# A change to a kernel

A Trainium2 kernel in raw Bass. Each change is traced through the code before it is run; then its result is given, and at the end why.

## The inputs

From the reference program:

~~~python
kernel_name = 'mk_macaron_d1_jaxref_r8_3975e0'
_drawn_inputs = setup_inputs
def setup_inputs(seed: int=0):
    np.random.seed(seed)
    _w = jnp.asarray
    def _L0_attn_setup():
        import jax, jax.numpy as jnp
        import numpy as np
        HEADS = 16
        KV_HEADS = 4
        DIM_HEAD = 128
        DIM = 256
        ROPE_BASE = 10000.0
        def rotate_half(t):
            t1, t2 = jnp.split(t, 2, axis=-1)
            return jnp.concatenate((-t2, t1), axis=-1)
        def apply_rotary(t, cos, sin):
            return t * cos + rotate_half(t) * sin
        key = jax.random.key(seed)
        ks = jax.random.split(key, 6)
        b, n = (4, 128)
        s = 1.0 / np.sqrt(DIM)
        x = jax.random.normal(ks[0], (b, n, DIM), dtype=jnp.float32)
        Wq = jax.random.normal(ks[1], (DIM, HEADS * DIM_HEAD), dtype=jnp.float32) * s
        Wk = jax.random.normal(ks[2], (DIM, KV_HEADS * DIM_HEAD), dtype=jnp.float32) * s
        Wv = jax.random.normal(ks[3], (DIM, KV_HEADS * DIM_HEAD), dtype=jnp.float32) * s
        Wo = jax.random.normal(ks[4], (HEADS * DIM_HEAD, DIM), dtype=jnp.float32) * s
        head_scale = 1.0 + 0.02 * jax.random.normal(ks[5], (1, HEADS, 1, 1), dtype=jnp.float32)
        return {'x': x, 'Wq': Wq, 'Wk': Wk, 'Wv': Wv, 'Wo': Wo, 'head_scale': head_scale}
    _L0_attn_in = _L0_attn_setup()
    def _L0_ffn_setup():
        import jax, jax.numpy as jnp
        import numpy as np
        D_MODEL = 256
        D_EXPERT = 1024
        EPS = 1e-08
        def ternary_quant(w):
            scale = jnp.mean(jnp.abs(w)) + EPS
            q = jnp.clip(jnp.round(w / scale), -1.0, 1.0) * scale
            return w + jax.lax.stop_gradient(q - w)
        key = jax.random.key(seed)
        k_x, k_up, k_gate, k_down = jax.random.split(key, 4)
        std_in = 1.0 / np.sqrt(D_MODEL)
        std_exp = 1.0 / np.sqrt(D_EXPERT)
        return {'x': jax.random.normal(k_x, (4, 256, D_MODEL), dtype=jnp.float32), 'W_up': jax.random.normal(k_up, (D_EXPERT, D_MODEL), dtype=jnp.float32) * std_in, 'W_gate': jax.random.normal(k_gate, (D_EXPERT, D_MODEL), dtype=jnp.float32) * std_in, 'W_down': jax.random.normal(k_down, (D_MODEL, D_EXPERT), dtype=jnp.float32) * std_exp}
    _L0_ffn_in = _L0_ffn_setup()
    _d = {'L0_attn_x': _L0_attn_in['x'], 'L0_attn_Wq': _L0_attn_in['Wq'], 'L0_attn_Wk': _L0_attn_in['Wk'], 'L0_attn_Wv': _L0_attn_in['Wv'], 'L0_attn_Wo': _L0_attn_in['Wo'], 'L0_attn_head_scale': _L0_attn_in['head_scale'], 'L0_ffn_W_up': _L0_ffn_in['W_up'], 'L0_ffn_W_gate': _L0_ffn_in['W_gate'], 'L0_ffn_W_down': _L0_ffn_in['W_down']}
    _x0 = _d['L0_attn_x']
    _d['L0_attn_x'] = jax.random.normal(jax.random.fold_in(jax.random.key(seed), 1), (16, 256, 256), dtype=_x0.dtype)
    del _x0
    return _d
def setup_inputs(seed=0):
    import zlib
    import numpy as np
    out = dict(_drawn_inputs(seed))
    spreads = {}
    factors = {}
    for name, (base, spread) in spreads.items():
        noise = np.random.default_rng([zlib.crc32(name.encode()), seed]).standard_normal(out[name].shape)
        drawn = base * np.exp(spread * noise) if base else spread * noise
        out[name] = jnp.asarray(drawn.astype(out[name].dtype))
    for name, factor in factors.items():
        out[name] = (out[name] * factor).astype(out[name].dtype)
    return out
~~~

## The kernel

This version passes the check below. Parts that the changes do not touch are left out, as marked.

~~~python
from contextlib import ExitStack
import numpy as np
import concourse.bass as bass
from concourse import mybir
F32 = mybir.dt.float32
F16 = mybir.dt.float16
ALU = mybir.AluOpType
ACT = mybir.ActivationFunctionType
AX = mybir.AxisListType
BATCH, SEQ, D = 16, 256, 256
HEADS, KV, DH = 16, 4, 128
E = 1024
TOK = BATCH * SEQ
P = 128
DC = D // P
FC = E // P
TILE = 512
TILES = TOK // TILE
SUB = TILE // P
PAIRS = HEADS // 2
STEPS = BATCH * PAIRS
EPS = 1e-5
LNS = 16.0
WTOP = 1024.0
WMIN = 1e-12
QS = 2.0 ** -7
VS = 2.0 ** -8
PS = 2.0 ** 12
HSC = 2.0 ** -5
MASKED = -1e36
def program(nc, x, wq, wk, wv, wo, hscale, wu, wg, wd, cos_t, sin_t, out):
    ctx = ExitStack()
    with ctx:
        def sb(name, shape, dt):
            return ctx.enter_context(nc.sbuf_tensor(name, shape, dt))
        def pb(name):
            return ctx.enter_context(nc.psum_tensor(name, [P, 512], F32))
        def sem(name):
            return ctx.enter_context(nc.semaphore(name))
        X = sb("X", [P, TOK // P * D], F32)
        XX = sb("XX", [P, BATCH * 2 * DC * SEQ], F16)
        XXB = XX[:, :].rearrange("p (b m) -> p b m", b=BATCH)
        NHL = sb("NHL", [P, 2, 2, 512], F16)
        NHL2 = sb("NHL2", [P, 2, 512], F16)
        TU = sb("TU", [P, DC, E], F16)
        TG = sb("TG", [P, DC, E], F16)
        TD = sb("TD", [P, FC, D], F16)
        WQH, WQL = (sb(n, [P, DC, HEADS * DH], F16) for n in ("WQH", "WQL"))
        WKH, WKL = (sb(n, [P, DC, KV * DH], F16) for n in ("WKH", "WKL"))
        WVH, WVL = (sb(n, [P, DC, KV * DH], F16) for n in ("WVH", "WVL"))
        WOH, WOL = (sb(n, [P, HEADS, D], F16) for n in ("WOH", "WOL"))
        ARENA = sb("ARENA", [P, 8192], F32)
        RQ, RO = ARENA[:, 0:4096], ARENA[:, 4096:8192]
        OH = ARENA[:, 0:2048].bitcast(F16)
        OL = ARENA[:, 2048:4096].bitcast(F16)
        XN7 = ARENA[:, 4096:5120].rearrange("p (t c s d) -> p t c s d", t=2, c=DC, s=2)
        IDF = sb("IDF", [P, P], F32)
        ONES = sb("ONES", [P, P], F32)
        MASK = sb("MASK", [P, 2 * P], F32)
        SCR = sb("SCR", [P, 9216], F32)
        RU, RG, RD = X[:, 4096:6144], X[:, 6144:8192], SCR[:, 4096:6144]
        RK, RV = SCR[:, 7168:8192], SCR[:, 8192:9216]
        def pieces(lo, hi, dt, b):
            a = SCR[:, lo:hi]
            return (a.bitcast(dt) if dt is not F32 else a).rearrange("p (b n) -> p b n", b=b)
        SG, H32 = pieces(0, 1024, F32, 2), pieces(1024, 2048, F32, 2)
        HH, HL = pieces(2048, 3072, F16, 4), pieces(3072, 4096, F16, 4)
        XN = SCR[:, 6144:7168].rearrange("p (t c s d) -> p t c s d", t=2, c=DC, s=2)
        M1, M2 = pieces(0, 1024, F32, 2), pieces(1024, 2048, F32, 2)
        QF, KF = pieces(3072, 4096, F32, 2), pieces(4096, 5120, F32, 2)
        VH, VL = (ARENA[:, lo:lo + 512].bitcast(F16).rearrange("p (g n) -> p g n", g=2) for lo in (6656, 7168))
        EX = SCR[:, 5632:7168].rearrange("p (b n) -> p b n", b=2)
        PR = ARENA[:, 5120:6656].bitcast(F16).rearrange("p (b n) -> p b n", b=2)
        PT = SCR[:, 7168:8704].bitcast(F16).rearrange("p (b k n) -> p b k n", b=2, k=12)
        XN2 = SCR[:, 8704:9216].rearrange("p (c s d) -> p c s d", c=DC, s=2)
        COS = sb("COS", [P, 256], F32)
        SIN = sb("SIN", [P, 256], F32)
        ST = sb("ST", [P, 4, 6], F32)
        MV = sb("MV", [P, 4, 2], F32)
        VE = sb("VE", [P, 4], F32)
        RSTD = sb("RSTD", [P, 4], F32)
        NB = sb("NB", [P, 4], F32)
        NEGHALF = sb("NEGHALF", [P, 4], F32)
        WARM = sb("WARM", [P, 2], F32)
        HS = sb("HS", [P, HEADS], F32)
        PSUMS = sb("PSUMS", [P, 4], F32)
        FSC = sb("FSC", [P, 4], F32)
        FHALF = sb("FHALF", [P, 4], F32)
        FNEG = sb("FNEG", [P, 4], F32)
        FREC = sb("FREC", [P, 4], F32)
        SU16 = sb("SU16", [P, 1], F32)
        CS = sb("CS", [P, 1], F32)
        CY0 = sb("CY0", [P, 1], F32)
        CY = sb("CY", [P, 1], F32)
        PMAX = sb("PMAX", [P, 16], F32)
        PM4 = sb("PM4", [P, P], F32)
        AMC = sb("AMC", [P, 1], F32)
        AMD = sb("AMD", [P, 4], F32)
        AMG = sb("AMG", [P, 4], F32)
        AREC = sb("AREC", [P, 4], F32)
        AFAC = sb("AFAC", [P, 4], F32)
        SCQ0 = sb("SCQ0", [P, 1], F32)
        SCQ = sb("SCQ", [P, 1], F32)
        CW0 = sb("CW0", [P, 1], F32)
        CW = sb("CW", [P, 1], F32)
        NM = sb("NM", [P, 2, 4], F32)
        RS = sb("RS", [P, 2, 4], F32)
        RI = sb("RI", [P, 2, 4], F32)
        bank = [pb(f"bank{i}") for i in range(8)]
        UB, GB, YB, TB = bank[0:2], bank[2:4], bank[4:6], bank[6:8]
        FTOT = [YB[i % 2][:, 0:1] for i in range(3)]
        AMAX = TB[1][:, 0:4]
        PJ, SBK, OB, WB, RB = bank[0:2], bank[2:4], (bank[4], bank[6]), bank[5], bank[7]
        xin = [sem(f"x_in{i}") for i in range(4)]
        ffn_raw = [sem(f"ffn_raw{i}") for i in range(3)]
        attn_raw, hs_in, tab_in = sem("attn_raw"), sem("hs_in"), sem("tab_in")
        consts = sem("consts_ready")
        neghalf = sem("neghalf_ready")
        ones = sem("ones_ready")
        f_part = [sem(f"f_partial{i}") for i in range(3)]
        tern = [sem(f"ternary_ready{i}") for i in range(3)]
        f_tot, f_sc, less = (sem(n) for n in ("f_total", "f_scales", "tern_cmp"))
        a_sc_dve = sem("a_scale_steps")
        hs_mul, a_part, a_tot, a_sc = sem("wo_head_scaled"), sem("a_partial"), sem("a_total"), sem("a_scales")
        a_turn, a_diag = sem("a_partial_turned"), sem("a_diagonal")
        w_hi, w_ready = sem("w_hi"), sem("attn_weights_ready")
        ln_st, ln_mv, ln_ve, ln_rs, ln_nb, ln_xn, ln_hi, ln_lo = (
            sem("ln_" + n) for n in ("stats", "meanvar", "vareps", "rstd", "bias", "xn", "hi", "lo"))
        ln_x = [sem(f"ln_turned{i}") for i in range(2)]
        ln_t0, ln_xh0, ln_xl0 = (sem("ln_first_" + n) for n in ("turned", "xh", "xl"))
        ff = [{n: sem(f"{n}_{l}") for n in ("u_done", "g_done", "silu_done", "h_done", "hh_done", "hl_done",
                                            "down_done", "y_done", "x_done")} for l in range(2)]
        half_done, out_done = sem("last_sums_half_done"), sem("out_done")
        proj, swap, mul, add, v_hi, v_lo = (
            sem(n) for n in ("proj_done", "rope_swapped", "rope_mul", "rope_add", "v_hi", "v_lo"))
        s_done, mx, ex, rcp, pn = (
            sem(n) for n in ("scores_done", "max_done", "exp_done", "recip_done", "probs_normed"))
        pt_t = [sem(f"probs_turned{i}") for i in range(2)]
        p_hi, p_lo, o_done, oh, ol = (
            sem(n) for n in ("probs_hi", "probs_lo", "o_done", "o_hi", "o_lo"))
        w_done, x2, a_st, a_mv, a_ve, a_rs, a_xn, a_hi, a_lo, a_x = (
            sem("at_" + n) for n in ("wo_done", "x2", "stats", "meanvar", "vareps", "rstd", "xn", "hi", "lo", "turned"))
        xv = x.rearrange("b (t p) d -> p (b t) d", p=P)
        ov = out.rearrange("b (t p) d -> p (b t) d", p=P)
        XV = X[:, :].rearrange("p (j d) -> p j d", d=D)
        def wait(eng, s, value):
            if not isinstance(value, int) or value > 0:
                eng.wait_ge(s, value)
        def wait_alone(eng, s, value):
            if not isinstance(value, int):
                value = eng.to_reg(value)
                eng.wait_ge(consts, 5)
            eng.wait_ge(s, value)
        BLOCKS = ((0, 128), (128, 384))
        flat = lambda a: a[:, :, :].rearrange("p c n -> p (c n)")
        CUTS = [(RQ, WQH, WQL, 1024, 0), (RK, WKH, WKL, 256, 1), (RV, WVH, WVL, 256, 2), (RO, WOH, WOL, 1024, 3)]
        CUT0 = 4
        LAG = 3
        EARLY = 3
        TERNARY = {-1: [(0, 0), (1, 0)], 0: [(0, 1), (1, 1), (0, 2)], 1: [(2, 0)], 2: [(2, 1), (1, 2)], 4: [(0, 3), (1, 3)],
                   5: [(2, 2)], 7: [(2, 3)]}
        ORDER = [q for f in TERNARY for q in TERNARY[f]]
        MAXIMA = {9: [(1, 0)], 13: [(0, 1)], 15: [(0, 0)], 18: [(2, 0), (3, 0)], 20: [(0, 2)], 21: [(3, 3)], 22: [(0, 3), (3, 1)],
                  29: [(3, 2)]}
        def quarter(i, q):
            raw, t = ((RU, TU), (RG, TG), (RD, TD))[i]
            if i < 2:
                cut = lambda a: a[:, :, q * 256:(q + 1) * 256]
                return cut(raw.rearrange("p (c e) -> p c e", c=DC)), cut(t)
            return raw[:, q * 512:(q + 1) * 512], flat(t)[:, q * 512:(q + 1) * 512]
        def real(b, i, lag):
            return not isinstance(b, int) or 0 <= PAIRS * b + i - lag < STEPS
        NORMS = {}
        def norm_job(q, tile, stats, bias, center, hi, lo):
            for work, piece in (("stats", stats), ("bias", bias), ("center", center), ("hi", hi), ("lo", lo)):
                NORMS.setdefault((work, piece), []).append((q, tile))
        norm_job(1, 1, -1, 1, 2, 3, 3)
        for n in range(1, TILES):
            at = FC * n
            if n < TILES - 1:
                norm_job(2 * n, n + 1, at, at + 2, at + 3, at + 3, at + 3)
                norm_job(2 * n + 1, n - 1, at + 4, at + 6, at + 7, at + 9, at + 9)
            else:
                norm_job(2 * n, n - 1, at + 3, at + 5, at + 6, at + 6, at + 7)
        def norms(work, n, f):
            return NORMS.get((work, FC * n + f), ())
        def turned_ahead(q):
            return (q + 1) % 2, q // 2
        def ends(b):
            return None if isinstance(b, int) and not 0 <= b - 2 < BATCH else b - 2
        def x_tile(n, part, c):
            return XXB[:, bass.ds(2 * n, 2), part * 512 + c * SEQ:part * 512 + (c + 1) * SEQ]
        def x_rows(b, part, c, lo=0, size=SEQ):
            return XX[:, bass.ds(b * 1024 + (part * 512 + c * SEQ + lo), size)]
        def batches(eng, body):
            body(0)
            body(1)
            with eng.Fori(2, BATCH) as b:
                body(b)
            body(BATCH)
        def for_tiles(eng, body):
            body(0)
            with eng.Fori(1, TILES) as n:
                body(n)
        block = ctx.enter_context(nc.Block())
        @block.sync
        def _(sp):
            sp.dma_start(XV[:, 0:4, :], xv[:, 0:4, :]).then_inc(xin[0], 16)
            sp.dma_start(RU, wu.rearrange("(c p) e -> p c e", p=P)).then_inc(ffn_raw[0], 16)
            sp.dma_start(RG, wg.rearrange("(c p) e -> p c e", p=P)).then_inc(ffn_raw[1], 16)
            sp.dma_start(RD, wd.rearrange("(c p) d -> p c d", p=P)).then_inc(ffn_raw[2], 16)
            sp.dma_start(XV[:, 4:8, :], xv[:, 4:8, :]).then_inc(xin[1], 16)
            sp.dma_start(XV[:, 8:12, :], xv[:, 8:12, :]).then_inc(xin[2], 16)
            sp.dma_start(RK, wk.rearrange("(c p) e -> p c e", p=P)).then_inc(attn_raw, 16)
            sp.dma_start(RV, wv.rearrange("(c p) e -> p c e", p=P)).then_inc(attn_raw, 16)
            sp.dma_start(RQ, wq.rearrange("(c p) e -> p c e", p=P)).then_inc(attn_raw, 16)
            sp.dma_start(RO, wo.rearrange("(h p) d -> p h d", p=P)).then_inc(attn_raw, 16)
            def turn_norm(q, tile, turned):
                if isinstance(q, int):
                    sp.wait_ge(ln_lo, q)
                else:
                    ready = sp.to_reg(q)
                    sp.wait_ge(consts, 5)
                    sp.wait_ge(ln_lo, ready)
                sp.dma_start_transpose(XX[:, bass.ds(tile * 2048, 2048)].rearrange("p (k n) -> p k n", n=P),
                                       NHL[:, :, :, :].rearrange("p t m n -> p (t m n)")).then_inc(ln_x[turned], 16)
            def turn_rows(e):
                if isinstance(e, int):
                    sp.wait_ge(a_lo, e + 1)
                else:
                    ready = sp.to_reg(e + 1)
                    sp.wait_ge(consts, 5)
                    sp.wait_ge(a_lo, ready)
                sp.dma_start_transpose(XX[:, bass.ds(e * 1024, 1024)].rearrange("p (k n) -> p k n", n=P),
                                       NHL2[:, :, :].rearrange("p m n -> p (m n)")).then_inc(a_x, 16)
            turn_norm(1, 1, 1)
            sp.wait_ge(tern[0], 4)
            sp.wait_ge(tern[1], 4)
            sp.dma_start(XV[:, 12:32, :], xv[:, 12:32, :]).then_inc(xin[3], 16)
            with sp.Fori(1, TILES - 1) as n:
                turn_norm(2 * n, n + 1, 0)
                turn_norm(2 * n + 1, n - 1, 1)
            turn_norm(2 * TILES - 2, TILES - 2, 0)
            def turn_probs(par):
                sp.dma_start_transpose(PT[:, par, :, :], PR[:, par, :]).then_inc(pt_t[par], 16)
            def batch(b):
                for i in range(PAIRS):
                    if real(b, i, 3):
                        e, par = PAIRS * b + i - 3, (i - 3) % 2
                        if isinstance(e, int):
                            sp.wait_ge(p_lo, e + 1)
                            wait(sp, o_done, e - 1)
                        else:
                            ready, used = sp.to_reg(e + 1), sp.to_reg(e - 1)
                            sp.wait_ge(consts, 5)
                            sp.wait_ge(p_lo, ready)
                            sp.wait_ge(o_done, used)
                        turn_probs(par)
                    if isinstance(b, int) and (b, i) == (0, 3):
                        turn_norm(2 * TILES - 1, TILES - 1, 1)
                    if i == 2 and ends(b) is not None:
                        turn_rows(ends(b))
            batches(sp, batch)
            turn_rows(BATCH - 1)
            with sp.Fori(0, TILES - 1) as n:
                sp.wait_ge(ff[1]["x_done"], n * SUB + SUB)
                sp.dma_start(ov[:, bass.ds(n * SUB, SUB), :], XV[:, bass.ds(n * SUB, SUB), :]).then_inc(out_done, 16)
            for half in range(2):
                j = TOK // P - SUB + 2 * half
                sp.wait_ge(ff[1]["x_done"], j + 2)
                sp.dma_start(ov[:, j:j + 2, :], XV[:, j:j + 2, :]).then_inc(out_done, 16)
            sp.wait_ge(out_done, 16 * (TILES + 1))
        @block.gpsimd
        def _(gp):
            gp.memset(NEGHALF[:, :], -0.5).then_inc(neghalf, 1)
            gp.memset(PMAX[:, :], 0.0).then_inc(consts, 1)
            gp.memset(IDF[:, :], 0.0).then_inc(consts, 1)
            gp.memset(MASK[:, :], 0.0).then_inc(consts, 1)
            gp.wait_ge(consts, 3)
            gp.affine_select(out=IDF[:, :], in_=IDF[:, :], compare_op=ALU.not_equal, fill=1.0, base=0,
                             pattern=[[-1, P]], channel_multiplier=1).then_inc(consts, 1)
            gp.affine_select(out=MASK[:, P:2 * P], in_=MASK[:, P:2 * P], compare_op=ALU.is_ge, fill=MASKED, base=0,
                             pattern=[[-1, P]], channel_multiplier=1).then_inc(consts, 1)
            gp.memset(ONES[:, :], 1.0).then_inc(ones, 1)
            gp.memset(PM4[:, :], 0.0).then_inc(ones, 1)
            def rstd(q):
                wait(gp, ln_xn, 4 * q)
                wait_alone(gp, ln_mv, 4 * q + 4)
                gp.tensor_scalar(VE[:, :], MV[:, :, 1], 1.0 / LNS ** 2, EPS / LNS ** 2, ALU.mult, ALU.add).then_inc(ln_ve, 1)
                gp.wait_ge(ln_ve, q + 1)
                gp.tensor_tensor(RSTD[:, :], VE[:, :], NEGHALF[:, :], ALU.pow).then_inc(ln_rs, 1)
            def piece(layer, n, f):
                s = ff[layer]
                gp.wait_ge(s["hh_done"], FC * n + f + 1)
                gp.tensor_tensor(HL[:, f % 4, :], H32[:, f % 2, :], HH[:, f % 4, :], ALU.subtract).then_inc(s["hl_done"], 1)
                if layer == 0:
                    for q, _ in norms("stats", n, f):
                        rstd(q)
                if layer == 1 and isinstance(n, int) and (n, f) == (0, EARLY):
                    rows_rstd(BATCH - 1)
            def ffn(layer, n):
                for f in range(EARLY if layer == 1 and isinstance(n, int) and n == 0 else 0, FC):
                    piece(layer, n, f)
            def rope_add(r, m, dst, scored):
                wait(gp, s_done, scored)
                gp.wait_ge(mul, r + 1)
                gp.tensor_tensor(dst, M1[:, m, :], M2[:, m, :], ALU.add).then_inc(add, 1)
            def rows_rstd(e):
                wait_alone(gp, a_mv, 2 * e + 2)
                gp.tensor_scalar(VE[:, 0:2], MV[:, 0:2, 1], 1.0 / LNS ** 2, EPS / LNS ** 2, ALU.mult, ALU.add).then_inc(a_ve, 1)
                gp.wait_ge(a_ve, e + 1)
                gp.tensor_tensor(RSTD[:, 0:2], VE[:, 0:2], NEGHALF[:, 0:2], ALU.pow).then_inc(a_rs, 1)
            def norm(e, par):
                wait_alone(gp, rcp, e + 1)
                for hh in range(2):
                    for blk, (lo, hi) in enumerate(BLOCKS):
                        c, lo, hi = 2 * hh + blk, 384 * hh + lo, 384 * hh + hi
                        last = gp.tensor_scalar(EX[:, par, lo:hi], EX[:, par, lo:hi], RI[:, par, c:c + 1], PS, ALU.mult, ALU.mult)
                last.then_inc(pn, 1)
            def batch(b):
                for i in range(PAIRS):
# ... lines 322 to 324 left out
                    if real(b, i, 0):
                        if k == 0:
                            if isinstance(b, int) and b + i == 0:
                                gp.wait_ge(ff[0]["down_done"], FC * TILES - 2)
                            rope_add(r - 1, 1 - m, KF[:, g, :], 8 * u - 8)
                        if isinstance(b, int) and b + i == 0:
                            gp.wait_ge(ff[0]["down_done"], FC * TILES)
                        rope_add(r, m, QF[:, i % 2, :], 2 * t - 2)
                    if real(b, i, 2):
                        norm(t - 2, i % 2)
                    if i == 0 and ends(b) is not None:
                        rows_rstd(ends(b))
                    if isinstance(b, int) and b == BATCH and 3 <= i < 3 + EARLY:
# ... lines 338 to 348 left out
        def _(act):
# ... lines 350 to 352 left out
            def first_hi():
                for c in range(DC):
                    act.wait_ge(ln_t0, c + 1)
                    act.copy(x_tile(0, 0, c), TB[c][:, :].rearrange("p (t n) -> p t n", t=2)).then_inc(ln_xh0, 1)
            def norm_center(q, tile):
                act.wait_ge(ln_nb, q)
                if q == 1:
                    act.wait_ge(ln_t0, DC)
                else:
                    act.wait_ge(ln_lo, q - 1)
                for s in range(SUB):
                    act.activation(XN[:, s // 2, :, s % 2, :], X[:, tile * (SUB * D) + s * D:tile * (SUB * D) + (s + 1) * D].rearrange("p (c d) -> p c d", c=DC),
                                   ACT.Identity, bias=NB[:, s:s + 1], scale=RSTD[:, s:s + 1]).then_inc(ln_xn, 1)
            def norm_hi(q, turned, times, rows=XN):
                act.wait_ge(ln_xn, 4 * q + 4)
                wait(act, ln_x[turned], 16 * times)
                act.copy(NHL[:, :, 0, :], rows.rearrange("p t c s d -> p t (c s d)")).then_inc(ln_hi, 1)
            def high(layer, n, f):
                s = ff[layer]
                j = FC * n + f
                act.wait_ge(s["h_done"], j + 1)
                wait(act, s["down_done"], j - 3)
                act.copy(HH[:, f % 4, :], H32[:, f % 2, :]).then_inc(s["hh_done"], 1)
            def piece(layer, n, f):
                s = ff[layer]
                j = FC * n + f
                if layer == 1 and isinstance(n, int) and j == 0:
# ... lines 380 to 383 left out
                if layer == 0 and n + f == 0:
                    act.wait_ge(ffn_raw[2], 16)
                    act.activation(flat(TD), RD, ACT.Abs, accum_out=PSUMS[:, 2:3]).then_inc(f_part[2], 1)
                if f > 0:
                    high(layer, n, f - 1)
                elif not isinstance(n, int) or n > 0:
                    high(layer, n - 1, FC - 1)
                if layer == 0:
# ... lines 392 to 398 left out
            def ffn(layer, n):
                for f in range(EARLY if layer == 1 and isinstance(n, int) and n == 0 else 0, FC):
                    piece(layer, n, f)
            def weights(n, f):
                h = FC * n + f - 10
                if 0 <= h < HEADS // 2:
# ... lines 405 to 407 left out
                    for h in range(2 * h, 2 * h + 2):
                        act.mul(RO[:, h * D:(h + 1) * D], RO[:, h * D:(h + 1) * D], HS[:, h:h + 1]).then_inc(hs_mul, 1)
                for i, piece in enumerate((2, 2, 5, 6)):
                    if n >= CUT0 and f == piece:
                        act.wait_ge(a_sc, 1)
# ... lines 413 to 415 left out
            def rows_hi(e):
                act.wait_ge(a_xn, 2 * e + 2)
                wait(act, a_x, 16 * e)
                act.copy(NHL2[:, 0, :], XN2.rearrange("p c s d -> p (c s d)")).then_inc(a_hi, 1)
# ... lines 420 to 430 left out
            def rope_swap(r, m):
                wait(act, add, r - 1)
                for d, s in ((0, 64), (64, 0)):
                    last = act.copy(M2[d:d + 64, m, :], PJ[m][s:s + 64, :])
                last.then_inc(swap, 1)
            def batch(b):
                for i in range(PAIRS):
                    g, k = divmod(i, 4)
                    u, t = 2 * b + g, PAIRS * b + i
                    if real(b, i, 0):
                        r, m = 5 * u + 1 + k, (5 * g + 1 + k) % 2
                        if k == 0:
                            act.wait_ge(proj, 6 * u + 1)
                            if isinstance(b, int) and b + i == 0:
                                act.wait_ge(ff[0]["hl_done"], FC * TILES - 1)
                            rope_swap(r - 1, 1 - m)
                        act.wait_ge(proj, 6 * u + 2 + k)
                        if isinstance(b, int) and b + i == 0:
                            act.wait_ge(ff[0]["hl_done"], FC * TILES)
                        rope_swap(r, m)
                        if isinstance(b, int) and b + i == 0:
                            act.activation(WARM[:, 1:2], NEGHALF[:, 0:1], ACT.Exp)
                    if real(b, i, 2):
                        e, par = t - 2, i % 2
                        wait(act, p_lo, e - 1)
                        for hh in range(2):
                            act.wait_ge(mx, 2 * e + hh + 1)
                            for blk, (lo, hi) in enumerate(BLOCKS):
                                c = 2 * hh + blk
                                last = act.activation(EX[:, par, 384 * hh + lo:384 * hh + hi], SBK[hh][:, lo:hi], ACT.Exp, bias=NM[:, par, c:c + 1],
# ... lines 461 to 471 left out
                    if real(b, i, 5):
# ... lines 473 to 475 left out
                        act.mul(OH[:, h:h + 2 * SEQ], OB[(i - 5) % 2][:, :], 1.0 / PS).then_inc(oh, 1)
                    if i == 2 and ends(b) is not None:
                        rows_hi(ends(b))
                    if isinstance(b, int) and b == BATCH and 2 <= i < 2 + EARLY:
# ... lines 480 to 486 left out
        def _(pe):
            def first_turn():
                for s in range(SUB):
                    pe.wait_ge(ln_xn, s + 1)
                for c in range(DC):
                    for s in range(SUB):
                        last = pe.transpose(TB[c][:, s * P:(s + 1) * P], XN[:, s // 2, c, s % 2, :], IDF[:, :])
                    last.then_inc(ln_t0, 1)
            def keep_warm(times):
                for _ in range(times):
                    pe.matmul(GB[1][:, 0:P], IDF[:, :], IDF[:, :], start=True, stop=True)
            def total(i):
                if i == 0:
                    pe.wait_ge(ones, 1)
                if i == 2:
                    pe.wait_ge(f_sc, 1)
                pe.wait_ge(f_part[i], 1)
                pe.matmul(FTOT[i], ONES[:, :], PSUMS[:, i:i + 1], start=True, stop=True).then_inc(f_tot, 1)
            def largest():
                pe.wait_ge(ones, 2)
                pe.wait_ge(a_part, 11)
                pe.transpose(TB[0][:, 0:P], PM4[:, :], IDF[:, :]).then_inc(a_turn, 1)
            def largest_everywhere():
                pe.wait_ge(a_diag, 2)
                pe.matmul(AMAX, ONES[:, :], AMD[:, :], start=True, stop=True).then_inc(a_tot, 1)
            def up(layer, n, f):
                s = ff[layer]
                j = FC * n + f
                making = layer == 0 and isinstance(n, int) and n == 0 and f % 2 == 0
# ... lines 516 to 531 left out
                    pe.wait_ge(ex, 2 * STEPS - 1 + j)
                for a in range(2):
                    for c in range(DC):
                        last = pe.matmul(GB[f % 2][:, :], TG[:, c, f * P:(f + 1) * P], x_tile(n, a, c),
                                         start=a + c == 0, stop=a + c == 2)
                last.then_inc(s["g_done"], 1)
            def down(layer, n, f):
                s = ff[layer]
                j = FC * n + f
                pe.wait_ge(s["hl_done"], j + 1)
                if f == 0:
                    wait(pe, s["x_done"], SUB * n - SUB // 2 if not isinstance(n, int) or n > 0 else 0)
                if isinstance(n, int) and n == 0:
                    if layer == 0 and f % 2 == 0:
                        pe.wait_ge(tern[2], f // 2 + 1)
                    if layer == 1 and f == 0:
                        pe.wait_ge(x2, 2 * BATCH)
                for sub in range(SUB):
                    if f == 0 and sub == SUB // 2:
                        wait(pe, s["x_done"], SUB * n)
                    for a, hs in enumerate((HH, HL)):
                        last = pe.matmul(YB[sub // 2][:, (sub % 2) * D:(sub % 2 + 1) * D], hs[:, f % 4, sub * P:(sub + 1) * P],
                                         TD[:, f, :], start=f == 0 and a == 0 and sub % 2 == 0,
                                         stop=f == FC - 1 and a == 1, skip_group_check=True)
                    if layer == 1 and isinstance(n, int) and (n, f, sub) == (TILES - 1, FC - 1, 1):
                        last.then_inc(half_done, 1)
                last.then_inc(s["down_done"], 1)
            def pairs(dst, lh, ll, rh, rl, n, start, stop):
                todo = [(l, r, c) for l, r in ((lh, rh), (lh, rl), (ll, rh)) for c in range(n)]
                for x, (l, r, c) in enumerate(todo):
                    last = pe.matmul(dst, l(c), r(c), start=start and x == 0, stop=stop and x == len(todo) - 1,
                                     skip_group_check=True)
                return last
            def project_qk(dst, wh, wl, h0, b):
                for hh in range(2):
                    w = slice((h0 + hh) * DH, (h0 + hh + 1) * DH)
                    last = pairs(dst[:, hh * SEQ:(hh + 1) * SEQ], lambda c: wh[:, c, w], lambda c: wl[:, c, w],
                                 lambda c: x_rows(b, 0, c), lambda c: x_rows(b, 1, c), DC, hh == 0, hh == 1)
                last.then_inc(proj, 1)
            def ffn(layer, n, prev, first=0):
                for f in range(first, FC):
                    up(layer, n, f)
                    if layer == 0 and isinstance(n, int) and n + f == 0:
                        total(2)
                    if layer == 0 and (n, f) == (CUT0 - 1, FC - 1):
                        largest()
                    if layer == 0 and (n, f) == (CUT0, 0):
                        largest_everywhere()
                    if layer == 0 and isinstance(n, int) and (n, f) == (TILES - 1, FC - 1):
                        pe.wait_ge(w_ready, 4 * len(CUTS))
                        pe.wait_ge(ff[0]["silu_done"], FC * TILES - 1)
                        pe.wait_ge(ln_x[1], 16 * (TILES - 1))
                        project_qk(PJ[0], WKH, WKL, 0, 0)
                    if f >= LAG:
                        down(layer, n, f - LAG)
                    elif prev:
                        down(layer, n - 1, f + FC - LAG)
            pe.wait_ge(consts, 5)
            keep_warm(20)
# ... lines 591 to 593 left out
            total(1)
            ffn(0, 0, False)
            for n in range(1, TILES):
                if n == 1:
                    pe.wait_ge(ln_x[1], 16)
                else:
                    pe.wait_ge(ln_x[0], 16 * (n - 1))
                ffn(0, n, True)
            def project_v(dst, b, g):
                for j in range(2):
                    w = slice(g * 256, g * 256 + 256)
                    last = pairs(dst[:, j * 256:(j + 1) * 256], lambda c: x_rows(b, 0, c, j * P, P), lambda c: x_rows(b, 1, c, j * P, P),
                                 lambda c: WVH[:, c, w], lambda c: WVL[:, c, w], DC, j == 0, j == 1)
                last.then_inc(proj, 1)
            def scores(t, i, u):
                pe.wait_ge(add, 5 * u + i % 4 + 2)
                g, kv = i // 4, i % 4 // 2
                for hh in range(2):
                    wait(pe, ex, 2 * t + hh - 1)
                    bk = SBK[hh]
                    for blk, (lo, hi) in enumerate(BLOCKS):
                        last = pe.matmul(bk[:, lo:hi], QF[:, i % 2, hh * SEQ + blk * P:hh * SEQ + (blk + 1) * P],
                                         KF[:, g, kv * SEQ:kv * SEQ + hi - lo], start=blk == 0, stop=blk == 1,
                                         skip_group_check=True)
                    last.then_inc(s_done, 1)
            def values(t, i, u, done):
# ... lines 620 to 625 left out
                for hh in range(2):
                    ph, pl = (PT[:, i % 2, b0 + 3 * hh:b0 + 3 * hh + 3, :].rearrange("p k n -> p (k n)") for b0 in (0, 6))
                    o = hh * SEQ
                    pairs(ob[:, o:o + 256], lambda c: v[0][0], lambda c: v[1][0],
                          lambda c: ph[:, 0:256], lambda c: pl[:, 0:256], 1, hh == 0, False)
                    last = pairs(ob[:, o + 128:o + 256], lambda c: v[0][1], lambda c: v[1][1],
                                 lambda c: ph[:, 256:384], lambda c: pl[:, 256:384], 1, False, hh == 1)
                last.then_inc(o_done, 1)
            def output(b, i):
                pe.wait_ge(ol, PAIRS * (b - 1) + i + 1)
                if i == 0:
                    wait(pe, x2, 2 * (b - 1))
                for h in (2 * i, 2 * i + 1):
                    for j in range(2):
                        rows = slice(h * SEQ + j * P, h * SEQ + (j + 1) * P)
                        last = pairs(WB[:, j * 256:(j + 1) * 256], lambda c: OH[:, rows], lambda c: OL[:, rows],
                                     lambda c: WOH[:, h, :], lambda c: WOL[:, h, :], 1, h == 0 and j == 0, h == HEADS - 1 and j == 1)
                if i == PAIRS - 1:
                    last.then_inc(w_done, 1)
            def batch(b):
                for i in range(PAIRS):
# ... lines 647 to 649 left out
                    if real(b, i, 0):
                        r, m = 5 * u + 1 + k, (5 * g + 1 + k) % 2
                        if k == 0 and (not isinstance(b, int) or b + i > 0):
                            wait(pe, mul, r - 2)
                            project_qk(PJ[1 - m], WKH, WKL, 2 * g, b)
                        wait(pe, mul, r - 1)
                        if isinstance(b, int) and b + i == 0:
                            pe.wait_ge(ff[0]["silu_done"], FC * TILES)
                        project_qk(PJ[m], WQH, WQL, 8 * g + 2 * k, b)
                        if isinstance(b, int) and b + i == 0:
                            for f in range(FC - LAG, FC):
                                down(0, TILES - 1, f)
                    if real(b, i, 2):
                        scores(t - 2, (i - 2) % PAIRS, unit(2))
                    if isinstance(b, int) and b == BATCH:
                        for pair in {2: (2, 3), 3: (4,), 4: (5,)}.get(i, ()):
                            output(b, pair)
                    if isinstance(b, int) and (b, i) == (BATCH, 3):
                        up(1, 0, 1)
                    if real(b, i, 5):
                        if isinstance(b, int) and (b, i) == (0, 5):
                            pe.wait_ge(ln_x[1], 16 * TILES)
                        values(t - 5, (i - 5) % PAIRS, unit(5), 16 * (4 * b + (i - 5) // 2 + 1))
                    if isinstance(b, int) and b == BATCH and i in (2, 4):
                        if i == 2:
                            pe.wait_ge(a_x, 32)
                        up(1, 0, i - 2)
                    if real(b, i, 0) and k == 3:
                        wait(pe, v_lo, u)
                        if isinstance(b, int) and b == 0:
                            pe.wait_ge(ln_x[0], 16 * (TILES - 1))
                        project_v(RB, b, g)
                    if not isinstance(b, int) or 0 < b < BATCH or b == BATCH and i in (0, 1, 6, 7):
                        output(b, i)
            batches(pe, batch)
            ffn(1, 0, False, EARLY)
            with pe.Fori(1, TILES) as n:
                pe.wait_ge(a_x, 32 * n + 32)
                ffn(1, n, True)
            for f in range(FC - LAG, FC):
                down(1, TILES - 1, f)
        @block.vector
        def _(ve):
            def stats(q, tile):
                for s in range(SUB):
                    ve.bn_stats(ST[:, s, :], X[:, bass.ds(tile * (SUB * D) + s * D, D)]).then_inc(ln_st, 1)
                for s in range(SUB):
                    wait_alone(ve, ln_st, 4 * q + s + 1)
                    ve.bn_aggr(MV[:, s, :], ST[:, s, :]).then_inc(ln_mv, 1)
            def center(q, tile, rows=XN):
                ve.wait_ge(ln_rs, q + 1)
                if isinstance(q, int) and q == 1:
                    ve.wait_ge(ln_t0, DC)
                else:
                    wait(ve, ln_lo, q - 1)
                for s in range(SUB):
                    ve.tensor_scalar(rows[:, s // 2, :, s % 2, :], X[:, bass.ds(tile * (SUB * D) + s * D, D)].rearrange("p (c d) -> p c d", c=DC),
                                     MV[:, s, 0:1], RSTD[:, s:s + 1], ALU.subtract, ALU.mult).then_inc(ln_xn, 1)
            def first_lo():
                for c in range(DC):
                    ve.wait_ge(ln_xh0, c + 1)
                    ve.tensor_tensor(x_tile(0, 1, c), TB[c][:, :].rearrange("p (t n) -> p t n", t=2), x_tile(0, 0, c),
                                     ALU.subtract).then_inc(ln_xl0, 1)
            def norm_lo(q, rows=XN):
                ve.wait_ge(ln_hi, q)
                ve.tensor_tensor(NHL[:, :, 1, :], rows.rearrange("p t c s d -> p t (c s d)"), NHL[:, :, 0, :],
                                 ALU.subtract).then_inc(ln_lo, 1)
            def residual(layer, tile):
                s = ff[layer]
                last = layer == 1 and isinstance(tile, int) and tile == TILES - 1
                if last:
                    ve.wait_ge(half_done, 1)
                else:
                    ve.wait_ge(s["down_done"], FC * tile + FC)
                for sub in range(SUB):
                    if last and sub == 2:
                        ve.wait_ge(s["down_done"], FC * TILES)
                    rows = X[:, bass.ds(tile * (SUB * D) + sub * D, D)]
                    ve.scalar_tensor_tensor(rows, YB[sub // 2][:, (sub % 2) * D:(sub % 2 + 1) * D], CY[:, 0:1], rows,
                                            ALU.mult, ALU.add).then_inc(s["x_done"], 1)
            def norm_bias(q):
                ve.wait_ge(ln_rs, q + 1)
                ve.scalar_tensor_tensor(NB[:, :], MV[:, :, 0], -1.0, RSTD[:, :], ALU.mult, ALU.mult).then_inc(ln_nb, 1)
            def piece(layer, n, f, prev):
                s = ff[layer]
                j = FC * n + f
                ve.wait_ge(s["silu_done"], j + 1)
                ve.wait_ge(s["g_done"], j + 1)
                wait(ve, s["hl_done"], j - 1)
                ve.scalar_tensor_tensor(H32[:, f % 2, :], SG[:, f % 2, :], CS[:, 0:1], GB[f % 2][:, :],
                                        ALU.mult, ALU.mult).then_inc(s["h_done"], 1)
                if layer == 0 and n == 0 and f in TERNARY:
                    ternary(f)
                if layer == 1 and isinstance(n, int) and n == 0:
                    last_rows(f)
                if layer == 0:
                    for q, _ in norms("lo", n, f):
                        norm_lo(q)
                if f == LAG - 1 and prev:
                    residual(layer, n - 1)
                if layer == 0:
                    for q, tile in norms("stats", n, f):
                        if tile < n:
                            ve.wait_ge(s["x_done"], SUB * tile + SUB)
                        stats(q, tile)
                    for q, _ in norms("bias", n, f):
                        norm_bias(q)
                    weights(n, f)
            def ffn(layer, n, prev):
                for f in range(EARLY if layer == 1 and isinstance(n, int) and n == 0 else 0, FC):
                    piece(layer, n, f, prev)
            def weights(n, f):
                piece = FC * n + f
                for w, part in MAXIMA.get(piece, ()):
# ... lines 764 to 766 left out
                    ve.tensor_reduce(PMAX[:, 4 * part + w:4 * part + w + 1], (RQ, RK, RV, RO)[w][:, part * 1024:(part + 1) * 1024],
                                     AX.X, ALU.max, apply_absolute_value=True).then_inc(a_part, 1)
                if piece == max(MAXIMA):
                    ve.wait_ge(a_part, 10)
# ... lines 771 to 774 left out
                if (n, f) == (CUT0, 0):
                    scales()
                for i, at in enumerate((2, 5, 6, 7)):
                    if n >= CUT0 and f == at:
                        raw, hi, lo, size, c = CUTS[i]
# ... lines 780 to 783 left out
            def ternary(f):
                if f == -1:
                    for i in range(2):
                        ternary_scale(i)
                        ternary_piece(i, 0)
                        if i == 0:
                            first_lo()
                else:
                    for i, q in TERNARY[f]:
                        ternary_piece(i, q)
                if f == 0:
                    ternary_scale(2)
            def ternary_piece(i, q):
                raw, t = quarter(i, q)
                ve.tensor_scalar(t, raw, FNEG[:, i:i + 1], None, ALU.is_lt).then_inc(less, 1)
                ve.wait_ge(less, ORDER.index((i, q)) + 1)
                ve.scalar_tensor_tensor(t, raw, FHALF[:, i:i + 1], t, ALU.is_gt, ALU.subtract).then_inc(tern[i], 1)
# ... lines 801 to 819 left out
            def diagonal():
                ve.wait_ge(a_turn, 1)
                ve.tensor_reduce(AMC[:, :], TB[0][:, 0:P], AX.X, ALU.max).then_inc(a_diag, 1)
                ve.wait_ge(a_diag, 1)
                ve.tensor_scalar(AMD[:, :], IDF[:, 0:4], AMC[:, 0:1], None, ALU.mult).then_inc(a_diag, 1)
            def scales():
                ve.wait_ge(a_tot, 1)
                ve.tensor_scalar(AMG[:, :], AMAX, WMIN, None, ALU.max).then_inc(a_sc_dve, 1)
                ve.wait_ge(a_sc_dve, 1)
                ve.reciprocal(AREC[:, :], AMG[:, :])
                ve.tensor_tensor(SCQ0[:, :], AMG[:, 0:1], AMG[:, 1:2], ALU.mult)
                ve.tensor_tensor(CW0[:, :], AMG[:, 2:3], AMG[:, 3:4], ALU.mult).then_inc(a_sc_dve, 1)
                ve.wait_ge(a_sc_dve, 2)
                ve.tensor_scalar(SCQ[:, :], SCQ0[:, :], -DH ** -0.5 / (WTOP * LNS * QS) ** 2, None, ALU.mult)
                ve.tensor_scalar(CW[:, :], CW0[:, :], 1.0 / (VS * WTOP * LNS * WTOP), None, ALU.mult)
                ve.tensor_scalar(AFAC[:, :], AREC[:, :], WTOP, None, ALU.mult).then_inc(a_sc, 1)
# ... lines 836 to 848 left out
            def rope_mul(r, m):
                wait(ve, add, r - 1)
                ve.wait_ge(swap, r + 1)
                two = lambda a: a.rearrange("p (h n) -> p h n", h=2)
                for dst, src, tb in ((M1[:, m, :], PJ[m][:, :], COS), (M2[:, m, :], M2[:, m, :], SIN)):
                    last = ve.tensor_tensor(two(dst), two(src), tb[:, :].unsqueeze(1).to_broadcast([P, 2, SEQ]), ALU.mult)
                last.then_inc(mul, 1)
            def batch(b):
                for i in range(PAIRS):
                    g, k = divmod(i, 4)
                    u, t = 2 * b + g, PAIRS * b + i
                    r, m = 5 * u + 1 + k, (5 * g + 1 + k) % 2
                    if i == 0 and ends(b) is not None:
                        rows_residual(ends(b))
                    if k == 0 and real(b, i, 0):
                        rope_mul(r - 1, 1 - m)
                    if real(b, i, 2):
                        e, par = t - 2, i % 2
                        for hh in range(2):
                            wait_alone(ve, s_done, 2 * e + hh + 1)
                            for blk, (lo, hi) in enumerate(BLOCKS):
                                c = 2 * hh + blk
                                last = ve.tensor_tensor_reduce(SBK[hh][:, lo:hi], SBK[hh][:, lo:hi], MASK[:, 256 - (hi - lo):256],
# ... lines 872 to 890 left out
                    if k == 3 and real(b, i, 0):
                        ve.wait_ge(v_hi, u + 1)
                        ve.scalar_tensor_tensor(VL[:, g, :], RB[:, :], VS, VH[:, g, :], ALU.mult, ALU.subtract).then_inc(v_lo, 1)
                    if i == 2 and ends(b) is not None:
                        rows_lo(ends(b))
                    if i == 1 and ends(b) is not None:
                        rows_center(ends(b))
                    if i == 0 and ends(b) is not None:
                        rows_stats(ends(b))
                    if isinstance(b, int) and b == BATCH and 3 <= i < 3 + EARLY:
# ... lines 901 to 903 left out
                    if isinstance(b, int) and (b, i) == (0, 1):
                        ve.wait_ge(ff[0]["x_done"], SUB * TILES)
                        stats(2 * TILES - 1, TILES - 1)
                    if isinstance(b, int) and (b, i) == (0, 2):
                        center(2 * TILES - 1, TILES - 1, XN7)
            def rows_residual(e):
                ve.wait_ge(w_done, e + 1)
                for j in range(2):
                    rows = X[:, bass.ds(e * (2 * D) + j * D, D)]
                    ve.scalar_tensor_tensor(rows, WB[:, j * 256:(j + 1) * 256], CW[:, 0:1], rows, ALU.mult, ALU.add).then_inc(x2, 1)
            def rows_stats(e):
                for j in range(2):
                    wait_alone(ve, x2, 2 * e + j + 1)
                    ve.bn_stats(ST[:, j, :], X[:, bass.ds(e * (2 * D) + j * D, D)]).then_inc(a_st, 1)
                for j in range(2):
                    wait_alone(ve, a_st, 2 * e + j + 1)
                    ve.bn_aggr(MV[:, j, :], ST[:, j, :]).then_inc(a_mv, 1)
            def rows_center(e):
                ve.wait_ge(a_rs, e + 1)
                wait(ve, a_lo, e)
                for j in range(2):
                    ve.tensor_scalar(XN2[:, :, j, :], X[:, bass.ds(e * (2 * D) + j * D, D)].rearrange("p (c d) -> p c d", c=DC),
                                     MV[:, j, 0:1], RSTD[:, j:j + 1], ALU.subtract, ALU.mult).then_inc(a_xn, 1)
            def rows_lo(e):
                ve.wait_ge(a_hi, e + 1)
                ve.tensor_tensor(NHL2[:, 1, :], XN2.rearrange("p c s d -> p (c s d)"), NHL2[:, 0, :],
                                 ALU.subtract).then_inc(a_lo, 1)
            def last_rows(f):
                if f == EARLY + 1:
                    rows_center(BATCH - 1)
                if f == EARLY + 3:
                    rows_lo(BATCH - 1)
# ... lines 936 to 942 left out
def rotary_tables():
    inv = (1.0 / np.float32(10000.0) ** (np.arange(0, DH, 2, dtype=np.float32) / np.float32(DH))).astype(np.float32)
    ang = (np.arange(SEQ, dtype=np.float32)[None, :] * inv[:, None]).astype(np.float32)
    c, s = np.cos(ang), np.sin(ang)
    c, s = np.float32(QS) * c.astype(np.float32), np.float32(QS) * s.astype(np.float32)
    return np.concatenate([c, c]), np.concatenate([-s, s])
def kernel(**inputs):
# ... lines 950 to 961 left out
    for name, a in data.items():
        arrays["in_" + name] = np.ascontiguousarray(a)
        args.append(nc.dram_tensor("in_" + name, a.shape, mybir.dt.from_np(a.dtype), kind="ExternalInput").ap())
    args.append(nc.dram_tensor("out", (BATCH, SEQ, D), F32, kind="ExternalOutput").ap())
# ... lines 966 to 968 left out
~~~

## The check

Each version is built for the chip and then run in the instruction-level simulator with its race detector on. The run must end, and the outputs must be finite and agree with the reference within bounds. A version can fail by a data race, a semaphore race, a deadlock, NaN or inf, wrong values, a read of memory that it has not written, or a refusal by the build. The simulator fills memory that was never written with NaN and refuses most reads of bytes that still belong to an earlier tile.

## Change 1, to the kernel above

~~~diff
--- before.py
+++ after.py
@@ -130,7 +130,7 @@
         ln_t0, ln_xh0, ln_xl0 = (sem("ln_first_" + n) for n in ("turned", "xh", "xl"))
         ff = [{n: sem(f"{n}_{l}") for n in ("u_done", "g_done", "silu_done", "h_done", "hh_done", "hl_done",
                                             "down_done", "y_done", "x_done")} for l in range(2)]
-        half_done, out_done = sem("last_sums_half_done"), sem("out_done")
+        rows_summed, out_done = sem("last_rows_summed"), sem("out_done")
         proj, swap, mul, add, v_hi, v_lo = (
             sem(n) for n in ("proj_done", "rope_swapped", "rope_mul", "rope_add", "v_hi", "v_lo"))
         s_done, mx, ex, rcp, pn = (
@@ -265,11 +265,10 @@
             with sp.Fori(0, TILES - 1) as n:
                 sp.wait_ge(ff[1]["x_done"], n * SUB + SUB)
                 sp.dma_start(ov[:, bass.ds(n * SUB, SUB), :], XV[:, bass.ds(n * SUB, SUB), :]).then_inc(out_done, 16)
-            for half in range(2):
-                j = TOK // P - SUB + 2 * half
-                sp.wait_ge(ff[1]["x_done"], j + 2)
-                sp.dma_start(ov[:, j:j + 2, :], XV[:, j:j + 2, :]).then_inc(out_done, 16)
-            sp.wait_ge(out_done, 16 * (TILES + 1))
+            for j in range(TOK // P - SUB, TOK // P):
+                sp.wait_ge(ff[1]["x_done"], j + 1)
+                sp.dma_start(ov[:, j, :], XV[:, j, :]).then_inc(out_done, 16)
+            sp.wait_ge(out_done, 16 * (TILES - 1 + SUB))
         @block.gpsimd
         def _(gp):
             gp.memset(NEGHALF[:, :], -0.5).then_inc(neghalf, 1)
@@ -553,9 +552,18 @@
                         last = pe.matmul(YB[sub // 2][:, (sub % 2) * D:(sub % 2 + 1) * D], hs[:, f % 4, sub * P:(sub + 1) * P],
                                          TD[:, f, :], start=f == 0 and a == 0 and sub % 2 == 0,
                                          stop=f == FC - 1 and a == 1, skip_group_check=True)
-                    if layer == 1 and isinstance(n, int) and (n, f, sub) == (TILES - 1, FC - 1, 1):
-                        last.then_inc(half_done, 1)
                 last.then_inc(s["down_done"], 1)
+            def last_downs():
+                s = ff[1]
+                for half in range(2):
+                    for f in range(FC - LAG, FC):
+                        pe.wait_ge(s["hl_done"], FC * (TILES - 1) + f + 1)
+                        for j in range(2):
+                            sub = 2 * half + j
+                            for a, hs in enumerate((HH, HL)):
+                                last = pe.matmul(YB[half][:, j * D:(j + 1) * D], hs[:, f % 4, sub * P:(sub + 1) * P],
+                                                 TD[:, f, :], start=False, stop=f == FC - 1 and a == 1, skip_group_check=True)
+                    last.then_inc(rows_summed, 1)
             def pairs(dst, lh, ll, rh, rl, n, start, stop):
                 todo = [(l, r, c) for l, r in ((lh, rh), (lh, rl), (ll, rh)) for c in range(n)]
                 for x, (l, r, c) in enumerate(todo):
@@ -686,8 +694,7 @@
             with pe.Fori(1, TILES) as n:
                 pe.wait_ge(a_x, 32 * n + 32)
                 ffn(1, n, True)
-            for f in range(FC - LAG, FC):
-                down(1, TILES - 1, f)
+            last_downs()
         @block.vector
         def _(ve):
             def stats(q, tile):
@@ -717,13 +724,11 @@
             def residual(layer, tile):
                 s = ff[layer]
                 last = layer == 1 and isinstance(tile, int) and tile == TILES - 1
-                if last:
-                    ve.wait_ge(half_done, 1)
-                else:
+                if not last:
                     ve.wait_ge(s["down_done"], FC * tile + FC)
                 for sub in range(SUB):
-                    if last and sub == 2:
-                        ve.wait_ge(s["down_done"], FC * TILES)
+                    if last and sub % 2 == 0:
+                        ve.wait_ge(rows_summed, sub // 2 + 1)
                     rows = X[:, bass.ds(tile * (SUB * D) + sub * D, D)]
                     ve.scalar_tensor_tensor(rows, YB[sub // 2][:, (sub % 2) * D:(sub % 2 + 1) * D], CY[:, 0:1], rows,
                                             ALU.mult, ALU.add).then_inc(s["x_done"], 1)
~~~

### Trace

1. The diff, hunk by hunk.
- Hunk 1 renames semaphore `half_done` to `rows_summed`; the semaphore count is unchanged.
- Hunk 2 (sync): the last tile is stored as four one-block DMAs, j = 28..31, each after `ff[1]["x_done"] >= j + 1`; final wait `out_done >= 16 * (TILES - 1 + SUB)`. Touches `XV`, `ov`.
- Hunk 3 (PE): removes the `half_done` increment from `down`; adds `last_downs`, with matmuls into `YB[half]` (banks 4, 5) from `HH`, `HL`, `TD`, a wait on `hl_done` and increments of `rows_summed`.
- Hunk 4 (PE): `down(1, 7, f)` for f = 5, 6, 7 is replaced by `last_downs()`.
- Hunk 5 (DVE): `residual` for layer 1, tile 7 waits on `rows_summed` before sub 0 and sub 2.

2. Constants. TOK = 4096, TILES = 8, SUB = 4, FC = 8, LAG = 3, `TOK // P` = 32. For tile 7, j = 56 + f. Layer 1 `down_done` used to reach 64. The loop `ffn(1, n, True)` ends at n = 7, f = 7 with `down(1, 7, 4)`, so the count is now 7 × 8 + 5 = 61. The increments 62, 63 and 64 go with the removed calls.

3. Who waits on `ff[1]["down_done"]` above 61?
- `residual`: `FC * tile + FC` for tiles 0..6 needs at most 56; the wait on `FC * TILES` = 64 is removed by hunk 5.
- `high`: `wait(act, s["down_done"], j - 3)`; the largest j is 63, which needs 60, and 60 ≤ 61.
- The printed GpSimd waits on `down_done` name `ff[0]`, whose `down(0, TILES - 1, f)` calls stay.
Parts of `batch`, `piece` and the engine tails are left out; the printed waits are all reachable.

4. Waits that went with the removed `down` calls. For f = 5, 6, 7 the `x_done` waits need `f == 0`, and the `tern` and `x2` waits need `n == 0`, so neither applied. Only `pe.wait_ge(s["hl_done"], j + 1)` ran, with 62, 63, 64. `last_downs` waits on `FC * (TILES - 1) + f + 1` = 62, 63, 64 in half 0 and again in half 1, where the values are already met. No wait is lost.

5. Are the operands ready and stable? `hs[:, f % 4, ...]` uses slots 1, 2, 3 for f = 5, 6, 7. `HL` slot f % 4 is written by GpSimd with `.then_inc(s["hl_done"], 1)`, after `gp.wait_ge(s["hh_done"], FC * n + f + 1)`, so `hl_done >= j + 1` covers both `HL` and the ACT copy into `HH`. Half 1 now reads slot 1 later than before, after `hl_done >= 64`. Could a later piece overwrite slot 1? That would be j = 65, and the last piece is j = 63, slot 3. The three slots are distinct and have no further writer.

6. Matmul coverage. Old: f in 5..7, sub in 0..3, a in 0..1, 24 matmuls. New: half 0 covers sub 0, 1 into `YB[0][:, 0:256]` and `[:, 256:512]`; half 1 covers sub 2, 3 into `YB[1]`. With `sub = 2 * half + j`, `sub // 2` = half and `sub % 2` = j, so destination, `sub * P:(sub + 1) * P` and `TD[:, f, :]` match the old lines. The count is 2 × 3 × 2 × 2 = 24. Operands remain F16 SBUF [128,128] and [128,256], output fp32 PSUM within one bank.

7. Written-bits. `start=False` on all: the old expression `f == 0 and a == 0 and sub % 2 == 0` was false for f ≥ 5. The groups for tile 7 were opened by `down(1, 7, 0)`, sub 0 starting bank 4 and sub 2 bank 5. The Trainium skill, PSUM — Partial Sum Buffer, states that a first matmul clears bits only in its own bank, and that one without the flag adds where the bit is set. Between them, `up` starts only other banks (`GB` is 2, 3 in the printed line). Per output region the order of additions stays f = 5, 6, 7 with `HH` before `HL`, so sums are the same. `stop` falls on f = 7, a = 1 for each j, as before.

8. `rows_summed`. `last.then_inc(rows_summed, 1)` stands at the level of `for f`, once per half, on the matmul f = 7, j = 1, a = 1. Value 1 follows the final write to bank 4, value 2 the final write to bank 5. The Trainium skill, TensorE: Matmul & The Clock Gate, states that matmuls start and end in program order, so one increment on the last covers the earlier ones. The increment sits on the matmul itself, not on a sequencer instruction. One engine makes both increments in order; `>= 1` and `>= 2` each have one meaning.

9. Bank conflict between DVE reads and PE writes? `residual(1, 7)`: sub 0 waits `rows_summed >= 1`, and subs 0, 1 read `YB[0]`, bank 4, while PE writes half 1 into `YB[1]`, bank 5. Different banks. Sub 2 waits `>= 2`, then subs 2, 3 read bank 5, after which PE writes nothing. Were tile 6's residual reads finished before tile 7 wrote these banks? `down` at f = 0 waits `x_done >= SUB * n - SUB // 2` = 26 and then 28, unchanged lines. The call of `residual(1, 7)` is in the lines left out; `last` needs an integer tile, the same condition that selected `half_done`.

10. Deadlock? PE waits for `hl_done` 64 before `rows_summed` reaches 1. `hl_done` 64 needs `hh_done` 64, which needs `h_done` 64 and `down_done` 60. `h_done` 64 comes from DVE `piece(1, 7, 7)`, needing `silu_done`, `g_done` 64 and `hl_done` 62, none tied to `rows_summed`. The old `half_done` also came at f = 7 after `hl_done` 64, so the DVE dependency chain is no longer than it was. No cycle forms.

11. Stores. `x_done` of layer 1 counts one per sub: tile 7 gives 29, 30, 31, 32 for rows `X[:, 7168 + sub * 256 ...]`, which are blocks 28..31 of `XV`. j = 28 waits 29, j = 31 waits 32; each wait is met by the increment of the very instruction that writes block j. DVE's queue is strict FIFO and each instruction increments on completion. Could the DMA of block 28 overlap a DVE write? DVE then writes blocks 29..31, disjoint SBUF bytes. Destinations `ov[:, j, :]` are disjoint too. Both sides are [128, 256] fp32, contiguous 1 KiB per partition, with a static integer index, no cast: a plain copy from the sync queue.

12. `out_done`. The loop issues 7 DMAs, the tail 4: 11 × 16 = 176, and `16 * (TILES - 1 + SUB)` = 176. The Trainium skill, DMA: Bandwidth & Descriptors, warns that a partial count on a shared semaphore can be filled by another DMA; the single wait here is on the full total, which needs all eleven to land.

13. Weighing. No printed line shows a fault. The riskiest new access is DVE reading bank 4 while PE still accumulates; `ve.wait_ge(rows_summed, sub // 2 + 1)` closes it, together with half 1 writing only bank 5. The lowered `down_done` total of 61 meets every printed wait, the largest being 60. The remaining doubt lies in lines left out. The version is expected to pass.

Verdict before the run: it passes the check (chance of passing: 90 in 100).

### Result

The version passed the check.

## Why change 1 passed

A near version failed with a data race:

~~~text
PsumBankConflict: PSUM bank conflict (core 0): DVE READ(bank4) and the earlier PE WRITE(bank4) both use PSUM bank 4, partitions 0-31, and nothing orders them: the earlier instruction is PE instruction #7965 and engine DVE is only synchronized with PE instructions through #7959.
Prior Instruction I-5341 :  PE Matmult out=[dt.float32@bank4_set+256:[[512, 128], [1, 256]]] in=[dt.float16@TD_set+1792:[[2048, 128], [1, 256]], dt.float16@SCR_set+7808:[[18432, 128], [1, 128]]] start_tensor_calc=False stop_tensor_calc=True tile_size=(128, 128) tile_position=(0, 0)  update:S[last_rows_summed]++1
[cut]
~~~

From that version to this one:

~~~diff
--- before.py
+++ after.py
@@ -556,10 +556,12 @@
             def last_downs():
                 s = ff[1]
-                for sub in range(SUB):
+                for half in range(2):
                     for f in range(FC - LAG, FC):
                         pe.wait_ge(s["hl_done"], FC * (TILES - 1) + f + 1)
-                        for a, hs in enumerate((HH, HL)):
-                            last = pe.matmul(YB[sub // 2][:, (sub % 2) * D:(sub % 2 + 1) * D], hs[:, f % 4, sub * P:(sub + 1) * P],
-                                             TD[:, f, :], start=False, stop=f == FC - 1 and a == 1, skip_group_check=True)
+                        for j in range(2):
+                            sub = 2 * half + j
+                            for a, hs in enumerate((HH, HL)):
+                                last = pe.matmul(YB[half][:, j * D:(j + 1) * D], hs[:, f % 4, sub * P:(sub + 1) * P],
+                                                 TD[:, f, :], start=False, stop=f == FC - 1 and a == 1, skip_group_check=True)
                     last.then_inc(rows_summed, 1)
             def pairs(dst, lh, ll, rh, rl, n, start, stop):
@@ -726,6 +728,6 @@
                     ve.wait_ge(s["down_done"], FC * tile + FC)
                 for sub in range(SUB):
-                    if last:
-                        ve.wait_ge(rows_summed, sub + 1)
+                    if last and sub % 2 == 0:
+                        ve.wait_ge(rows_summed, sub // 2 + 1)
                     rows = X[:, bass.ds(tile * (SUB * D) + sub * D, D)]
                     ve.scalar_tensor_tensor(rows, YB[sub // 2][:, (sub % 2) * D:(sub % 2 + 1) * D], CY[:, 0:1], rows,
~~~

The weakest place was the DVE read of `YB` while PE still accumulated the last tile. Subs 0 and 1 share `YB[0]`, bank 4, at columns 0:256 and 256:512. The Trainium skill, PSUM — Partial Sum Buffer, states that two engines on one bank and quadrant collide even at disjoint columns, so the guard goes by bank; the message applies the same rule.

`for half in range(2)` finishes both subs of a bank before `last.then_inc(rows_summed, 1)`, and `ve.wait_ge(rows_summed, sub // 2 + 1)` holds the reads until then. PE afterwards writes only bank 5.

The near version looped `for sub in range(SUB)` and waited `rows_summed >= sub + 1`. Value 1 released the read of sub 0 while the matmuls of sub 1 still wrote bank 4. The message fits: the write is `bank4_set+256` with `stop_tensor_calc=True`, incrementing `last_rows_summed`, the last matmul of sub 1. PE #7965 minus #7959 is 6, the 3 × 2 matmuls of one sub, so DVE was synchronized likely only through the end of sub 0. The line of the reading instruction is cut from the message; it is likely sub 0's `scalar_tensor_tensor`.

The kernel before change 1 had the same read, protected by `half_done`, raised at `(TILES - 1, FC - 1, 1)`, the last write to bank 4. A chip run: not run.

The trace in hindsight. Step 9 decided it, with step 8: `rows_summed` reaches 1 only after the final write to bank 4, and half 1 writes only bank 5. The recount agrees: `down_done` 61, largest printed wait 60, 24 matmuls, `out_done` 176. The word "new" in step 13 is too strong: the kernel before change 1 already read bank 4 while PE wrote bank 5. The steps that rested on left-out lines include step 3 (no unprinted wait on `ff[1]["down_done"]` above 61), step 7 (the up-projection matmul and the banks it starts) and step 9 (the call of `residual(1, 7)`). The pass settles these for the simulator: the run ended with values within bounds.

To carry over. When a change releases reads of a PSUM accumulator in finer steps, list which outputs share a bank and quadrant, and check that the increment a reader waits on covers the last matmul into any of them, not just the last one into the columns being read.
